# Graph network node update with edge sums, residual MLP and normalization

A Trainium2 kernel in raw Bass, and a series of changes to it. Each change is traced through the code, then its result is given.

The kernel loads edge rows in groups through a ring of `SLOTS` slots. For each batch of groups the vector engine builds one-hot matrices from `local_t`, and the tensor engine uses them to sum edge rows per destination window into `sum_ps`. The scalar engine copies these sums to SBUF, a second matmul with `place` turns them into `turn_ps`, and the vector engine adds them into `agg_t` at bases read on the chip. Pieces of nodes whose sums are complete then pass through two matmuls with a ReLU, a residual and a normalization, interleaved with later batches. Explicit semaphores order the five queues, and a flag raised by `check` selects a general path when the edges do not fit the windows.

## The inputs

The reference program's inputs, by name, type and shape:

~~~text
x: float32 [6250, 128]
src: int32 [106250]
dst: int32 [106250]
edge_attr_128: float32 [106250, 128]
L0_gnn_u: float32 [64, 16]
L0_gnn_W1: float32 [272, 256]
L0_gnn_b1: float32 [256]
L0_gnn_W2: float32 [256, 128]
L0_gnn_b2: float32 [128]
~~~

## The kernel

This version passes the check below. Parts that the changes do not touch are left out, as marked.

~~~python
from contextlib import ExitStack
import concourse.bass as bass
from concourse import mybir
ALU = mybir.AluOpType
ACT = mybir.ActivationFunctionType
AX_X = mybir.AxisListType.X
F32 = mybir.dt.float32
I32 = mybir.dt.int32
P = 128
WIN = 32
R = 3
C = 4
ROWS = 128
TILES = C * R
SPAN = 112
EDGES_WIN = R * ROWS
EDGES_GRP = C * EDGES_WIN
SLOTS = 12
PAIR = 2
BUFFERS = 5
AHEAD = 5
IT = 6
BASE_PITCH = 8
BLOCK = 512
J = BLOCK // P
EPS = 1e-5
GEN_TILES = 10
COMPLETE_AT = [6, 12, 18, 24, 30, 36, 40, 46, 52, 58, 60, 64, 66, 67, 68]
SINGLE0 = 66
LATE_LOAD_AT = [2, 3, 4, 5, 7, 8]
LATE_TURN_STEP = [3, 5, 6]
LATE_SUM_STEP = [5, 6, 7]
def gnn_resnorm_kernel(nc: bass.Bass, x: bass.AP, dst: bass.AP, edges: bass.AP, u: bass.AP,
                       w1: bass.AP, b1: bass.AP, w2: bass.AP, b2: bass.AP, out: bass.AP):
    n_nodes, d = x.shape
    n_edges = edges.shape[0]
    d_glob = u.shape[1]
    hid = w1.shape[1]
    m_chunks = hid // P
    assert d == P and hid % P == 0 and w1.shape[0] == 2 * d + d_glob
    full_grp = n_edges // EDGES_GRP
    rest_edges = n_edges - full_grp * EDGES_GRP
    n_grp = full_grp + 1
    rest_wins, part_edges = divmod(rest_edges, EDGES_WIN)
    rest_rows, rest_tiles = divmod(part_edges, R)
    last_wins = rest_wins + 1
    agg_cols = (n_nodes // BLOCK + 1) * BLOCK
    assert rest_wins < C and 0 < rest_tiles and 0 < rest_rows < ROWS
    pad0 = (n_grp - 1) // WIN * WIN
    assert n_grp <= P and agg_cols >= n_nodes - 1 + SPAN
    n_big = 10
    late0 = n_big * BLOCK
    half = BLOCK // 2
    odd0 = late0 + 3 * half
    odd_nodes = n_nodes - odd0 - 2 * P
# ... lines 56 to 61 left out
    A, B, C_, ODD, E, END = range(n_big, n_pieces)
    LAST = n_big - 1
# ... lines 64 to 70 left out
    def groups(b):
        return range(batch_first[b], batch_first[b + 1])
# ... lines 73 to 96 left out
    with ExitStack() as ctx:
        def sb(name, shape, dt=F32):
            return ctx.enter_context(nc.sbuf_tensor(name, shape, dt))
        def psum(name, shape):
            return ctx.enter_context(nc.psum_tensor(name, shape, F32))
        def sem(name):
            return ctx.enter_context(nc.semaphore(name))
# ... lines 104 to 160 left out
        def rows(n, buffer):
            _, p, j = pieces[n]
            return buffer[0:p, x_slot[n]:x_slot[n] + j]
        def hidden_bank(n, m):
            _, p, j = pieces[n]
            if n < n_big:
                return hid_ps[m][:]
            bank, at = {A: (hid_ps[0], 0), B: (hid_ps[1], 0), C_: (keep_ps[0], 0), ODD: (xt_ps, 0),
                        E: (keep_ps[1], 0), END: ((xt_ps, 2 * P), (keep_ps[1], P))[m]}[n]
            return bank[:, at + m * p * j:at + (m + 1) * p * j]
        def late_cols(n):
            node0, p, j = pieces[n]
            return slice(node0 - late0, node0 - late0 + p * j)
        def part_cols(k):
            return slice(late_cols(late_parts[k][0]).start, late_cols(late_parts[k][-1]).stop)
        def hidden_out(n, m):
            _, p, j = pieces[n]
            to = hid_t[:, n % 2, m] if n < n_big else hid_t_late[:, (n - n_big) % 3, m, 0:p * j]
            return to
        def out_bank(n):
            return {B: hid_ps[0], ODD: hid_ps[0], E: hid_ps[1]}.get(n, out_ps)
        pad_set = sem("pad_set")
        dst_landed = sem("dst_landed")
        bases_landed = sem("bases_landed")
        weights_landed = sem("weights_landed")
        edges_landed = [sem(f"edges_landed{i}") for i in range(SLOTS)]
        x_landed = [sem(f"x_landed{k}") for k in range(len(turns))]
        consts_ready = sem("consts_ready")
        pool_step = sem("pool_step")
        agg_zeroed = sem("agg_zeroed")
        prep = sem("prep")
        local_turned = sem("local_turned")
        local_t_ready = sem("local_t_ready")
        worst_ready = sem("worst_ready")
        worst_turned = sem("worst_turned")
        flag_ready = sem("flag_ready")
        bias_summed = sem("bias_summed")
        bias_ready = sem("bias_ready")
        half_b2_ready = sem("half_b2_ready")
        onehot_ready = sem("onehot_ready")
        group_summed = sem("group_summed")
        batch_copied = sem("batch_copied")
        batch_turned = sem("batch_turned")
        group_added = sem("group_added")
        rel_ready = sem("rel_ready")
        rel_turned = sem("rel_turned")
        rel_t_ready = sem("rel_t_ready")
# ... lines 208 to 233 left out
        gen_zeroed = sem("gen_zeroed")
        gen_x_landed = sem("gen_x_landed")
        gen_x_turned = sem("gen_x_turned")
        gen_x_t_ready = sem("gen_x_t_ready")
        gen_hidden_summed = sem("gen_hidden_summed")
        gen_hidden_ready = sem("gen_hidden_ready")
        gen_out_summed = sem("gen_out_summed")
        gen_xb_ready = sem("gen_xb_ready")
        gen_y_ready = sem("gen_y_ready")
        gen_stats_ready = sem("gen_stats_ready")
        gen_moments_ready = sem("gen_moments_ready")
        gen_std_ready = sem("gen_std_ready")
        gen_rstd_ready = sem("gen_rstd_ready")
        gen_normalized = sem("gen_normalized")
        gen_stored = sem("gen_stored")
        PREP_BASE_F, PREP_LOCAL, PREP_EXTREME, PREP_VIOL, PREP_WORST_ROW = 2, 3, 4, 5, 6
        rel_at, spread_at, worst_at = (slice(n * P, n * P + n_grp) for n in range(3))
        n_weights = 7
        per_bank = BLOCK // n_grp
        turned_to = [xt_ps, hid_ps[0]]
        assert per_bank * len(turned_to) >= TILES
        WORST_STEP = out_step[1] - 2
        CHECK0 = WORST_STEP - 4
        assert out_step[0] < WORST_STEP and CHECK0 >= 0
        n_stores = 2 + (n_pieces - n_big) + 1
        block = ctx.enter_context(nc.Block())
        @block.sync
        def _(sp):
            dst_full = dst[0:full_grp * EDGES_GRP].rearrange("(g c e) -> g c e", c=C, e=EDGES_WIN)
            sp.dma_start(dst_rows[0:pad0], dst_full[0:pad0]).then_inc(dst_landed, 16)
            def load_group(g):
                slot = g % SLOTS
                if g >= SLOTS:
                    sp.wait_ge(group_summed, g - SLOTS + 1)
                if g < full_grp:
                    sp.dma_start(edge_ring[0:ROWS, slot].rearrange("p (c r) f -> p c (r f)", c=C),
                                 edges[g * EDGES_GRP:(g + 1) * EDGES_GRP, :]
                                 .rearrange("(c p r) f -> p c (r f)", c=C, p=ROWS)).then_inc(edges_landed[slot], 16)
                    return
                at = g * EDGES_GRP
                for c in range(rest_wins):
                    sp.dma_start(edge_ring[0:ROWS, slot, c * R:(c + 1) * R].rearrange("p r f -> p (r f)"),
                                 edges[at:at + EDGES_WIN, :].rearrange("(p r) f -> p (r f)", r=R)
                                 ).then_inc(edges_landed[slot], 16)
# ... lines 278 to 287 left out
            def load_x(n):
                node0, p, j = pieces[n]
                sp.dma_start(rows(n, x_all).rearrange("p j f -> p (j f)"),
                             x[node0:node0 + p * j, :].rearrange("(p j) f -> p (j f)", j=j)
                             ).then_inc(x_landed[n], 16)
            def load_x_late(k):
                n = A + k
                landed = x_landed[n_big + min(k // 2, 2)]
                if n == ODD:
                    for r0, r1 in ((0, odd_cut), (odd_cut, odd_nodes)):
                        sp.dma_start(x_all[r0:r1, x_slot[n]], x[odd0 + r0:odd0 + r1, :]).then_inc(landed, 16)
                    return
                node0, p, j = pieces[n]
                sp.dma_start(rows(n, x_all).rearrange("p j f -> p (j f)"),
                             x[node0:node0 + p * j, :].rearrange("(p j) f -> p (j f)", j=j)).then_inc(landed, 16)
            load_group(0)
            sp.wait_ge(pad_set, 1)
            sp.dma_start(dst_rows[pad0:full_grp], dst_full[pad0:full_grp]).then_inc(dst_landed, 16)
            sp.dma_start(dst_rows[full_grp:n_grp].rearrange("g c e -> g (c e)")[:, 0:rest_edges],
                         dst[full_grp * EDGES_GRP:n_edges].rearrange("(o e) -> o e", o=1)).then_inc(dst_landed, 16)
# ... lines 308 to 313 left out
            def store(n0, n1):
                node0, p, j = pieces[n0]
                nodes = sum(pieces[n][1] * pieces[n][2] for n in range(n0, n1))
                src = x_all[0:p, x_slot[n0]:x_slot[n0] + (n1 - n0) * j].rearrange("p (n j) f -> p n (j f)", j=j)
                to = out[node0:node0 + nodes, :].rearrange("(n p j) f -> p n (j f)", p=p, j=j)
                cut = p if p == P else odd_cut
                sp.dma_start(to[0:cut], src[0:cut]).then_inc(stored, 16)
                if cut < p:
                    sp.dma_start(to[cut:p], src[cut:p]).then_inc(stored, 16)
            def wait_scaled(n):
                if n in pool_scaled:
                    sp.wait_ge(late_normalized, n - pool_scaled.start + 1)
                else:
                    sp.wait_ge(normalized, sum(m not in pool_scaled for m in range(n + 1)))
# ... lines 328 to 367 left out
        def _(pool):
# ... lines 369 to 372 left out
            nc.gpsimd.iota(iota[:], [[1, BLOCK]], base=0, channel_multiplier=0,
                           allow_small_or_imprecise_dtypes=True).then_inc(consts_ready, 1)
            nc.gpsimd.memset(ident[:], 0.0).then_inc(consts_ready, 1)
            pool.wait_ge(consts_ready, 2)
            nc.gpsimd.affine_select(out=ident[:], in_=ident[:], compare_op=ALU.not_equal, fill=1.0, base=0,
# ... lines 378 to 387 left out
            def add_half_b2(k):
                pool.wait_ge(x_turned, k + 1)
                for n in turns[k][1]:
                    _, p, j = pieces[n]
                    xn = rows(n, x_all)
                    nc.gpsimd.tensor_tensor(xn, xn, half_b2[0:p].unsqueeze(1).broadcast_to([p, j, d]),
                                            ALU.add).then_inc(xb_ready, 1)
            def scale_rows(n):
                _, p, j = pieces[n]
                pool.wait_ge(rstd_ready, n + 1)
                for slot in range(x_slot[n], x_slot[n] + j):
                    last = nc.gpsimd.tensor_scalar(x_all[0:p, slot], x_all[0:p, slot], mean_var[0:p, slot, 0:1],
                                                   rstd[0:p, slot:slot + 1], ALU.subtract, ALU.mult)
                last.then_inc(late_normalized, 1)
            for b in range(scale_step[END] + 1):
                for k, (turn_step, _) in enumerate(turns):
# ... lines 404 to 409 left out
        def _(act):
            nc.scalar.preload_act_table(ACT.Sqrt)
            loads = [
                (w1_x[:], w1[0:d, :]),
                (w1_a[:], w1[d:2 * d, :]),
                (w1_u[:], w1[2 * d:2 * d + d_glob, :]),
                (u_col[:], u[0:1, :].rearrange("o g -> g o")),
                (b1_col[:], b1.rearrange("(m p) -> p m", p=P)),
                (w2_sb[:], w2.rearrange("(m p) f -> p m f", p=P)),
                (b2_rows[:], b2.rearrange("(o f) -> o f", o=1).broadcast_to([P, d])),
            ]
            assert len(loads) == n_weights
            act.dma_start(base_row[0:1, 0:n_grp],
                          dst.rearrange("(o e) -> o e", o=1)[:, 0:n_edges:EDGES_GRP],
                          allow_slow_non_contiguous=True).then_inc(bases_landed, 16)
            for to, src in loads:
                act.dma_start(to, src, allow_slow_non_contiguous=True).then_inc(weights_landed, 16)
            lt = local_t[:].rearrange("p (g t) -> p t g", t=TILES)
            t0 = 0
            for n, ps in enumerate(turned_to):
                act.wait_ge(local_turned, n + 1)
                t1 = min(t0 + per_bank, TILES)
                last = nc.scalar.copy(lt[0:ROWS, t0:t1],
                                      ps[0:ROWS, 0:(t1 - t0) * n_grp].rearrange("p (t g) -> p t g", g=n_grp))
                t0 = t1
            last.then_inc(local_t_ready, 1)
            def copy_batch(b):
                k = len(groups(b))
                act.wait_ge(group_summed, batch_first[b + 1])
                if b >= 2:
                    act.wait_ge(batch_turned, b - 1)
                w = C * WIN if b < n_batch - 1 else last_wins * WIN
                nc.scalar.copy(sums[0:w, b % 2, 0:k], sum_ps[0:w, 0:k * d].rearrange("s (k f) -> s k f", k=k)
                               ).then_inc(batch_copied, 1)
            def copy_x_t(k):
                part = turns[k][1]
                act.wait_ge(x_turned, k + 1)
                if 2 <= part[0] < n_big:
                    act.wait_ge(hidden_summed, m_chunks * (part[0] - 1))
                at = 0
                for n in part:
                    _, p, j = pieces[n]
                    to = x_t[:, n % 2] if n < n_big else x_t_late[:, late_cols(n)]
                    last = nc.scalar.copy(to.rearrange("f (p j) -> f j p", j=j),
                                          xt_ps[:, at:at + p * j].rearrange("f (j p) -> f j p", j=j))
                    at += p * j
                last.then_inc(x_t_ready, 1)
            def keep_chunk(m):
                act.wait_ge(late_x_summed, m + 1)
                nc.scalar.copy(x_hid_late[:, m], keep_ps[m][:, 0:2 * half]).then_inc(late_x_kept, 1)
            def relu(n):
                _, p, j = pieces[n]
                for m in range(m_chunks):
                    if n < n_big or n == END:
                        act.wait_ge(hidden_summed, m_chunks * n + m + 1)
                    elif n <= B:
                        act.wait_ge(late_added, m_chunks * (n - A) + m + 1)
                    else:
                        act.wait_ge(hidden_summed, m_chunks * (n + 1))
                    if m == 0 and (2 <= n < n_big or n >= n_big + 3):
                        act.wait_ge(out_summed, n - 1 if n < n_big else n - 2)
                    src = x_hid_late[:, m, late_cols(n)] if A <= n <= B else hidden_bank(n, m)
                    nc.scalar.activation(hidden_out(n, m).rearrange("h (j p) -> h j p", j=j),
                                         src.rearrange("h (p j) -> h j p", j=j), ACT.Relu,
                                         bias=bias[:, m:m + 1]).then_inc(hidden_ready, 1)
            def root(n):
                _, p, _ = pieces[n]
                act.wait_ge(moments_ready, n + 1)
                nc.scalar.activation(rows(n, std), rows(n, mean_var)[:, :, 1], ACT.Sqrt,
                                     bias=eps_col[0:p]).then_inc(std_ready, 1)
            for b in range(n_batch):
                copy_batch(b)
                if b == 0:
                    act.wait_ge(weights_landed, 16 * n_weights)
                    nc.scalar.mul(half_b2[:], b2_rows[:], 0.5).then_inc(half_b2_ready, 1)
                if b == 1:
                    act.wait_ge(bias_summed, 1)
                    for m in range(m_chunks):
                        last = nc.scalar.activation(bias[:, m:m + 1], out_ps[:, m:m + 1], ACT.Identity,
                                                    bias=b1_col[:, m:m + 1])
                    last.then_inc(bias_ready, 1)
                    act.wait_ge(bias_ready, 1)
                for n in range(LAST):
                    if root_step[n] == b:
# ... lines 494 to 508 left out
            root(END)
            act.wait_ge(flag_ready, 1)
            general = act.value_load(flag[0:1, 0:1], min_val=0, max_val=1)
            with act.If(general > 0):
                act.wait_ge(gen_start, 1)
                def gen_piece(n, p):
                    act.wait_ge(gen_x_turned, n + 1)
                    nc.scalar.copy(x_t[:, 0, 0:p], xt_ps[:, 0:p]).then_inc(gen_x_t_ready, 1)
                    for m in range(m_chunks):
                        act.wait_ge(gen_hidden_summed, m_chunks * n + m + 1)
                        nc.scalar.activation(hid_t[:, 0, m, 0:p], hid_ps[m][:, 0:p], ACT.Relu,
                                             bias=bias[:, m:m + 1]).then_inc(gen_hidden_ready, 1)
                    act.wait_ge(gen_moments_ready, n + 1)
                    nc.scalar.activation(std[0:p, 0:1], mean_var[0:p, 0, 1:2], ACT.Sqrt,
                                         bias=eps_col[0:p]).then_inc(gen_std_ready, 1)
# ... lines 524 to 527 left out
        def _(dve):
# ... lines 529 to 533 left out
            dve.wait_ge(consts_ready, 1)
            for n, (g, least) in enumerate(least_at):
                last = nc.vector.tensor_scalar(late_base[:, n:n + 1], row_no[:], g - 0.5, float(least),
                                               ALU.is_gt, ALU.mult)
            last.then_inc(pad_set, 1)
            dve.wait_ge(pad_set, 3)
            nc.vector.tensor_reduce(least_base[:], late_base[:], AX_X, ALU.max).then_inc(pad_set, 1)
            dve.wait_ge(bases_landed, 16)
            nc.vector.tensor_scalar(bases[0:1, :].rearrange("o (k i) -> o k i", i=BASE_PITCH)[:, :, 0:IT],
                                    base_row[0:1, :].rearrange("o (k i) -> o k i", i=IT),
                                    float(n_nodes - 1), 0.0, ALU.min, ALU.max).then_inc(prep, 1)
            dve.wait_ge(dst_landed, 48)
            nc.vector.tensor_copy(base_f[0:n_grp], dst_rows[0:n_grp, :, 0]).then_inc(prep, 1)
            dve.wait_ge(prep, PREP_BASE_F)
            nc.vector.tensor_scalar(rel[0:n_grp], base_f[0:n_grp], base_f[0:n_grp, 0:1], None,
                                    ALU.subtract).then_inc(rel_ready, 1)
            nc.vector.tensor_tensor(local_rows[0:n_grp], dst_rows[0:n_grp],
                                    base_f[0:n_grp].unsqueeze(2).broadcast_to([n_grp, C, EDGES_WIN]),
                                    ALU.subtract).then_inc(prep, 1)
            dve.wait_ge(rel_turned, 1)
            nc.vector.tensor_scalar(rel_t[:, 0:n_grp], out_ps[0:C, rel_at], win_row[:], None,
                                    ALU.subtract).then_inc(rel_t_ready, 1)
            dve.wait_ge(rel_spread, 1)
            nc.vector.tensor_scalar(rel_cols[:], out_ps[:, spread_at], row_no[:], None,
                                    ALU.add).then_inc(rel_cols_ready, 1)
            dve.wait_ge(prep, PREP_LOCAL)
            def make_onehot(b):
                g, k = batch_first[b], len(groups(b))
                if b >= BUFFERS:
                    dve.wait_ge(group_summed, batch_first[b - BUFFERS + 1])
                loc = local_t[0:ROWS, g * TILES:(g + k) * TILES].unsqueeze(2).broadcast_to([ROWS, k * TILES, WIN])
                cols = iota[0:ROWS, 0:WIN].unsqueeze(1).broadcast_to([ROWS, k * TILES, WIN])
                nc.vector.tensor_tensor(onehot[0:ROWS, b % BUFFERS, 0:k * TILES], cols, loc,
                                        ALU.is_equal).then_inc(onehot_ready, 1)
            def make_place(b):
                g, k = batch_first[b], len(groups(b))
                if b >= BUFFERS:
                    dve.wait_ge(batch_turned, b - BUFFERS + 1)
                if k == 1:
                    nc.vector.tensor_scalar(place[:, b % BUFFERS, 0], iota[:, 0:SPAN], rel_cols[:, g:g + 1], None,
                                            ALU.is_equal).then_inc(place_ready, 1)
                else:
                    cols = iota[:, 0:SPAN].unsqueeze(1).broadcast_to([P, k, SPAN])
                    at = rel_cols[:, g:g + k].unsqueeze(2).broadcast_to([P, k, SPAN])
                    nc.vector.tensor_tensor(place[:, b % BUFFERS, 0:k], cols, at, ALU.is_equal).then_inc(place_ready, 1)
            loaded = {}
            def load_bases(k):
                n = min(IT, n_grp - k * IT)
                _, vals = nc.values_load_multi_w_load_instructions(
                    bases[0:1, k * BASE_PITCH:k * BASE_PITCH + n], engines=[mybir.EngineType.DVE],
                    min_val=0, max_val=n_nodes - 1,
                    skip_runtime_bounds_check_because="bases were clamped to the nodes on the chip")
                return vals
            def add_batch(b):
                for i, g in enumerate(groups(b)):
                    if g % IT == 0:
                        loaded["bases"] = load_bases(g // IT)
                    if i == 0:
                        dve.wait_ge(batch_turned, b + 1)
                    if g > 0:
                        dve.wait_ge(group_added, g)
                    to = agg_t[:, bass.ds(loaded["bases"][g % IT], SPAN)]
                    nc.vector.tensor_tensor(to, to, turn_ps[:, i * SPAN:(i + 1) * SPAN],
                                            ALU.add).then_inc(group_added, 1)
            def norm_step(n, step):
# ... lines 599 to 608 left out
                elif step == 1:
                    dve.wait_ge(y_ready, n + 1)
                    for jj in range(j):
                        last = nc.vector.bn_stats(stats_n[:, jj], y_n[:, jj])
                    last.then_inc(stats_ready, 1)
                elif step == 2:
                    dve.wait_ge(stats_ready, n + 1)
                    for jj in range(j):
                        last = nc.vector.bn_aggr(moments_n[:, jj], stats_n[:, jj])
                    last.then_inc(moments_ready, 1)
                elif step == 3:
                    dve.wait_ge(std_ready, n + 1)
                    nc.vector.reciprocal(rstd_n, std_n).then_inc(rstd_ready, 1)
                elif step == 4:
                    dve.wait_ge(rstd_ready, n + 1)
                    for jj in range(j):
                        last = nc.vector.tensor_scalar(y_n[:, jj], y_n[:, jj], moments_n[:, jj, 0:1],
                                                       rstd_n[:, jj:jj + 1], ALU.subtract, ALU.mult)
                    last.then_inc(normalized, 1)
            def add_x_hidden(n):
                dve.wait_ge(hidden_summed, m_chunks * (n + 1))
                if n == A:
                    dve.wait_ge(late_x_kept, m_chunks)
                for m in range(m_chunks):
                    xh = x_hid_late[:, m, late_cols(n)]
                    nc.vector.tensor_tensor(xh, hidden_bank(n, m), xh, ALU.add).then_inc(late_added, 1)
            def check(step):
                if step == 0:
                    nc.vector.tensor_reduce(extreme[0:n_grp, 0], local_rows[0:n_grp], AX_X, ALU.max)
                elif step == 1:
                    nc.vector.tensor_reduce(extreme[0:n_grp, 1], local_rows[0:n_grp], AX_X, ALU.min).then_inc(prep, 1)
                elif step == 2:
                    dve.wait_ge(prep, PREP_EXTREME)
                    dve.wait_ge(pad_set, 4)
                    nc.vector.tensor_scalar(viol[0:n_grp, 0], extreme[0:n_grp, 0], float(WIN - 1), None, ALU.subtract)
                    nc.vector.tensor_scalar(viol[0:n_grp, 1], extreme[0:n_grp, 1], -1.0, None, ALU.mult)
                    nc.vector.tensor_scalar(viol[0:n_grp, 2], base_f[0:n_grp], -1.0, least_base[0:n_grp],
                                            ALU.mult, ALU.add)
                    nc.vector.tensor_scalar(viol[0:n_grp, 3], base_f[0:n_grp], float(n_nodes - 1), None,
                                            ALU.subtract)
                    nc.vector.tensor_scalar(viol[0:n_grp, 4], rel[0:n_grp], float(SPAN - WIN), None, ALU.subtract)
                    nc.vector.tensor_scalar(viol[0:n_grp, 5], rel[0:n_grp], -1.0, None, ALU.mult).then_inc(prep, 1)
                    dve.wait_ge(prep, PREP_VIOL)
                    nc.vector.tensor_reduce(worst[0:n_grp], viol[0:n_grp].rearrange("g v c -> g (v c)"), AX_X,
                                            ALU.max).then_inc(worst_ready, 1)
                elif step == 3:
                    dve.wait_ge(worst_turned, 1)
                    nc.vector.tensor_reduce(worst_row[0:1], out_ps[0:1, worst_at], AX_X,
                                            ALU.max).then_inc(prep, 1)
                    dve.wait_ge(prep, PREP_WORST_ROW)
                    nc.vector.tensor_scalar(flag[0:1], worst_row[0:1], 0.0, None, ALU.is_gt).then_inc(flag_ready, 1)
            dve.wait_ge(local_t_ready, 1)
            make_onehot(0)
            dve.wait_ge(rel_cols_ready, 1)
            make_place(0)
            make_onehot(1)
            dve.wait_ge(agg_zeroed, 1)
            for b in range(n_batch):
                if b == WORST_STEP + 1:
                    check(3)
                for n in (A, B):
                    if hidden_step[n] == b:
                        add_x_hidden(n)
                add_batch(b)
                for m in range(made_by[b - 1] if b > 0 else 2, made_by[b]):
                    make_onehot(m)
                    make_place(m - 1)
# ... lines 676 to 694 left out
            with dve.If(general > 0):
                dve.wait_ge(gen_start, 1)
                nc.vector.memset(agg_t[:], 0.0).then_inc(gen_zeroed, 1)
                dve.wait_ge(gen_zeroed, 1)
                def gen_match(tiles, tile_rows, t0, rel_count, tiles_before, adds_before):
                    for t in range(tiles):
                        dve.wait_ge(gen_tile_used, tiles_before + t - 1)
                        nc.vector.tensor_scalar(gen_onehot[0:tile_rows, t % 2], iota[0:tile_rows],
                                                gen_rel[0:tile_rows, t0 + t:t0 + t + 1], None,
                                                ALU.is_equal).then_inc(gen_onehot_ready, 1)
                    dve.wait_ge(gen_tile_used, tiles_before + tiles)
                    nc.vector.tensor_scalar(gen_rel[0:tile_rows, t0:t0 + tiles], gen_rel[0:tile_rows, t0:t0 + tiles],
                                            -float(BLOCK), None, ALU.add).then_inc(gen_rel_ready, 1)
                    dve.wait_ge(gen_rel_ready, rel_count)
                    dve.wait_ge(gen_added, adds_before)
                def gen_add(nb):
                    at = agg_t[:, bass.ds(nb * BLOCK, BLOCK)]
                    nc.vector.tensor_tensor(at, at, sum_ps[:, :], ALU.add).then_inc(gen_added, 1)
# ... lines 713 to 716 left out
                for nb in range(gen_blocks):
# ... lines 718 to 721 left out
                    nc.vector.tensor_scalar(gen_rel[0:gen_rest, GEN_TILES:], gen_rel[0:gen_rest, GEN_TILES:],
                                            -float(BLOCK), None, ALU.add).then_inc(gen_rel_ready, 1)
                    dve.wait_ge(gen_rel_ready, nb + 2)
                    gen_add(nb)
# ... lines 726 to 734 left out
                def gen_piece(n, p, loads):
# ... lines 736 to 746 left out
                    dve.wait_ge(gen_stats_ready, n + 1)
                    nc.vector.bn_aggr(mean_var[0:p, 0], stats[0:p, 0]).then_inc(gen_moments_ready, 1)
                    dve.wait_ge(gen_std_ready, n + 1)
                    nc.vector.reciprocal(rstd[0:p, 0:1], std[0:p, 0:1]).then_inc(gen_rstd_ready, 1)
                    dve.wait_ge(gen_rstd_ready, n + 1)
                    nc.vector.tensor_scalar(y_n, y_n, mean_var[0:p, 0, 0:1], rstd[0:p, 0:1],
                                            ALU.subtract, ALU.mult).then_inc(gen_normalized, 1)
                with dve.Fori(0, gen_x) as n:
                    gen_piece(n, P, 1)
                gen_piece(gen_x, gen_odd, 2)
        @block.tensor
        def _(pe):
            pe.wait_ge(consts_ready, 4)
            pe.wait_ge(rel_ready, 1)
            nc.tensor.transpose(out_ps[0:C, rel_at], rel[0:n_grp, :], ident[0:n_grp, 0:n_grp]).then_inc(rel_turned, 1)
            pe.wait_ge(rel_t_ready, 1)
            nc.tensor.matmul(out_ps[:, spread_at], to_window[:], rel_t[:, 0:n_grp], start=True,
                             stop=True).then_inc(rel_spread, 1)
            pe.wait_ge(prep, PREP_LOCAL)
            for t in range(TILES):
                c, r = divmod(t, R)
                ps, col = turned_to[t // per_bank], t % per_bank
                last = nc.tensor.transpose(ps[0:ROWS, col * n_grp:(col + 1) * n_grp], local_rows[0:n_grp, c, r::R],
                                           ident[0:n_grp, 0:n_grp])
                if col == per_bank - 1 or t == TILES - 1:
                    last.then_inc(local_turned, 1)
            def sum_group(b, i, g):
                slot, bank = g % SLOTS, sum_ps[:, i * d:(i + 1) * d]
                pe.wait_ge(edges_landed[slot], 16 * (g // SLOTS + (1 if g < full_grp else rest_wins + 3)))
                for r in range(R):
                    for c in range(C if g < full_grp else last_wins):
                        whole = g < full_grp or c < rest_wins
                        p = ROWS if whole else rest_rows + (r < rest_tiles)
                        last = nc.tensor.matmul(bank[c * WIN:(c + 1) * WIN],
                                                onehot[0:p, b % BUFFERS, i * TILES + c * R + r],
                                                edge_ring[0:p, slot, c * R + r],
                                                start=(r == 0), stop=(r == R - 1))
                last.then_inc(group_summed, 1)
            def sum_batch(b):
                pe.wait_ge(onehot_ready, b + 1)
                for i, g in enumerate(groups(b)):
                    sum_group(b, i, g)
            def turn_batch(b):
                pe.wait_ge(batch_copied, b + 1)
                pe.wait_ge(place_ready, b + 1)
                if b > 0:
                    pe.wait_ge(group_added, batch_first[b])
                w = C * WIN if b < n_batch - 1 else last_wins * WIN
                for i in range(len(groups(b))):
                    last = nc.tensor.matmul(turn_ps[:, i * SPAN:(i + 1) * SPAN], sums[0:w, b % 2, i],
                                            place[0:w, b % BUFFERS, i], start=True, stop=True)
                last.then_inc(batch_turned, 1)
            def turn_x(k):
                part = turns[k][1]
# ... lines 801 to 808 left out
                for n in part:
                    _, p, j = pieces[n]
                    for jj in range(j):
                        last = nc.tensor.transpose(xt_ps[:, at:at + p], x_all[0:p, x_slot[n] + jj], ident[0:p, 0:p])
                        at += p
                last.then_inc(x_turned, 1)
            def sum_x_kept():
                pe.wait_ge(x_t_ready, turned_at[A] + 1)
                for m in range(m_chunks):
                    nc.tensor.matmul(keep_ps[m][:, 0:2 * half], w1_x[:, m * P:(m + 1) * P], x_t_late[:, part_cols(0)],
                                     start=True, stop=True).then_inc(late_x_summed, 1)
            def sum_x_late(n, m, clear):
                nc.tensor.matmul(hidden_bank(n, m), w1_x[:, m * P:(m + 1) * P], x_t_late[:, late_cols(n)],
                                 start=clear, stop=False, skip_group_check=True)
            def sum_hidden_x(n):
                pe.wait_ge(x_t_ready, turned_at[n] + 1)
                if n > 0:
                    pe.wait_ge(hidden_ready, m_chunks * n)
                for m in range(m_chunks):
                    nc.tensor.matmul(hidden_bank(n, m), w1_x[:, m * P:(m + 1) * P], x_t[:, n % 2],
                                     start=True, stop=False)
            def sum_hidden_a(n):
                node0, p, j = pieces[n]
                pe.wait_ge(group_added, complete_at[n])
                if A <= n <= B:
                    pe.wait_ge(hidden_ready, m_chunks * n_big)
                for m in range(m_chunks):
                    if n == END:
                        pe.wait_ge(hidden_ready, m_chunks * (ODD + m + 1))
                    nc.tensor.matmul(hidden_bank(n, m), w1_a[:, m * P:(m + 1) * P], agg_t[:, node0:node0 + p * j],
                                     start=A <= n <= B, stop=True, skip_group_check=n > B).then_inc(hidden_summed, 1)
            def sum_out(n):
                _, p, j = pieces[n]
                if 0 < n <= A:
                    pe.wait_ge(y_ready, n)
                elif n in (B, E):
                    pe.wait_ge(late_added, m_chunks * (1 if n == B else 2))
                elif n > A:
                    pe.wait_ge(y_ready, {C_: A, ODD: B, END: C_}[n] + 1)
                if n == 1:
                    pe.wait_ge(flag_ready, 1)
                pe.wait_ge(hidden_ready, m_chunks * (n + 1))
                for jj in range(j):
                    for m in range(m_chunks):
                        last = nc.tensor.matmul(out_bank(n)[0:p, jj * d:(jj + 1) * d],
                                                hidden_out(n, m)[:, jj * p:(jj + 1) * p],
                                                w2_sb[:, m], start=(m == 0), stop=(m == m_chunks - 1))
                last.then_inc(out_summed, 1)
            pe.wait_ge(local_t_ready, 1)
            for b in range(n_batch):
                sum_batch(b)
                for n in range(n_pieces):
                    if n < n_big and hidden_x_step[n] == b:
                        sum_hidden_x(n)
                    if hidden_step[n] == b:
                        sum_hidden_a(n)
                for n in range(END):
                    if out_step[n] == b and n not in range(B, E):
                        sum_out(n)
                turn_batch(b)
                for n in range(B, E):
                    if out_step[n] == b:
                        sum_out(n)
                if b == 1:
                    pe.wait_ge(weights_landed, 16 * n_weights)
                    for m in range(m_chunks):
                        last = nc.tensor.matmul(out_ps[:, m:m + 1], w1_u[:, m * P:(m + 1) * P], u_col[:],
                                                start=True, stop=True)
                    last.then_inc(bias_summed, 1)
                if b == WORST_STEP:
                    pe.wait_ge(worst_ready, 1)
                    pe.wait_ge(y_ready, 1)
                    nc.tensor.transpose(out_ps[0:1, worst_at], worst[0:n_grp, 0:1],
                                        ident[0:n_grp, 0:n_grp]).then_inc(worst_turned, 1)
                for k, (turn_step, _) in enumerate(turns):
                    if turn_step == b:
# ... lines 885 to 898 left out
                if b == last_x_step:
                    pe.wait_ge(x_t_ready, len(turns))
                    sum_x_late(ODD, 0, True)
                    sum_x_late(ODD, 1, False)
# ... lines 903 to 907 left out
            with pe.If(general > 0):
# ... lines 909 to 929 left out
                def gen_piece(n, p, loads):
                    pe.wait_ge(gen_x_landed, 16 * n + 16 * loads)
                    nc.tensor.transpose(xt_ps[:, 0:p], x_all[0:p, 0], ident[0:p, 0:p]).then_inc(gen_x_turned, 1)
                    pe.wait_ge(gen_x_t_ready, n + 1)
                    for m in range(m_chunks):
# ... lines 935 to 939 left out
                    for m in range(m_chunks):
                        last = nc.tensor.matmul(out_ps[0:p, 0:d], hid_t[:, 0, m, 0:p], w2_sb[:, m],
                                                start=(m == 0), stop=(m == m_chunks - 1))
                    last.then_inc(gen_out_summed, 1)
                with pe.Fori(0, gen_x) as n:
                    gen_piece(n, P, 1)
                gen_piece(gen_x, gen_odd, 2)
_INS = ["x", "dst", "edge_attr_128", "L0_gnn_u", "L0_gnn_W1", "L0_gnn_b1", "L0_gnn_W2", "L0_gnn_b2"]
def kernel(**inputs):
# ... lines 949 to 954 left out
    for name in _INS:
        a = _np.ascontiguousarray(inputs[name])
        arrays[f"in_{name}_dram"] = a
        args.append(nc.dram_tensor(f"in_{name}_dram", a.shape, _mybir.dt.from_np(a.dtype), kind="ExternalInput").ap())
    shape = _np.shape(inputs["x"])
    args.append(nc.dram_tensor("out_0_dram", shape, _mybir.dt.float32, kind="ExternalOutput").ap())
# ... lines 961 to 964 left out
~~~

## The check

Each version is built for the chip and then run in the instruction-level simulator with its race detector on. The run must end, and the outputs must be finite and agree with the reference within bounds. A version can fail by a data race (a PSUM bank conflict among them), a semaphore race, a deadlock, NaN or inf, wrong values, a read of memory that it has not written, or a refusal by the build. The simulator fills memory that was never written with NaN and refuses most reads of bytes that still belong to an earlier tile.

## Change 1, to the kernel above

~~~diff
--- before.py
+++ after.py
@@ -30,6 +30,8 @@
 LATE_LOAD_AT = [2, 3, 4, 5, 7, 8]
 LATE_TURN_STEP = [3, 5, 6]
 LATE_SUM_STEP = [5, 6, 7]
+LATE_OUT_STEP = [31, 33, 34, 36, 36, 37]
+BEFORE_TURN = (0, 3)
 def gnn_resnorm_kernel(nc: bass.Bass, x: bass.AP, dst: bass.AP, edges: bass.AP, u: bass.AP,
                        w1: bass.AP, b1: bass.AP, w2: bass.AP, b2: bass.AP, out: bass.AP):
     n_nodes, d = x.shape
@@ -189,6 +191,7 @@
         pool_step = sem("pool_step")
         agg_zeroed = sem("agg_zeroed")
         prep = sem("prep")
+        local_made = sem("local_made")
         local_turned = sem("local_turned")
         local_t_ready = sem("local_t_ready")
         worst_ready = sem("worst_ready")
@@ -246,12 +249,11 @@
         gen_rstd_ready = sem("gen_rstd_ready")
         gen_normalized = sem("gen_normalized")
         gen_stored = sem("gen_stored")
-        PREP_BASE_F, PREP_LOCAL, PREP_EXTREME, PREP_VIOL, PREP_WORST_ROW = 2, 3, 4, 5, 6
+        PREP_BASE_F, PREP_EXTREME, PREP_VIOL, PREP_WORST_ROW = 2, 3, 4, 5
         rel_at, spread_at, worst_at = (slice(n * P, n * P + n_grp) for n in range(3))
         n_weights = 7
-        per_bank = BLOCK // n_grp
-        turned_to = [xt_ps, hid_ps[0]]
-        assert per_bank * len(turned_to) >= TILES
+        turned_to = [xt_ps, hid_ps[0], hid_ps[1], keep_ps[0]]
+        assert R * n_grp <= BLOCK and len(turned_to) == C
         WORST_STEP = out_step[1] - 2
         CHECK0 = WORST_STEP - 4
         assert out_step[0] < WORST_STEP and CHECK0 >= 0
@@ -425,14 +427,10 @@
             for to, src in loads:
                 act.dma_start(to, src, allow_slow_non_contiguous=True).then_inc(weights_landed, 16)
             lt = local_t[:].rearrange("p (g t) -> p t g", t=TILES)
-            t0 = 0
-            for n, ps in enumerate(turned_to):
-                act.wait_ge(local_turned, n + 1)
-                t1 = min(t0 + per_bank, TILES)
-                last = nc.scalar.copy(lt[0:ROWS, t0:t1],
-                                      ps[0:ROWS, 0:(t1 - t0) * n_grp].rearrange("p (t g) -> p t g", g=n_grp))
-                t0 = t1
-            last.then_inc(local_t_ready, 1)
+            for c, ps in enumerate(turned_to):
+                act.wait_ge(local_turned, c + 1)
+                nc.scalar.copy(lt[0:ROWS, c * R:(c + 1) * R],
+                               ps[0:ROWS, 0:R * n_grp].rearrange("p (r g) -> p r g", g=n_grp)).then_inc(local_t_ready, 1)
             def copy_batch(b):
                 k = len(groups(b))
                 act.wait_ge(group_summed, batch_first[b + 1])
@@ -547,16 +545,17 @@
             dve.wait_ge(prep, PREP_BASE_F)
             nc.vector.tensor_scalar(rel[0:n_grp], base_f[0:n_grp], base_f[0:n_grp, 0:1], None,
                                     ALU.subtract).then_inc(rel_ready, 1)
-            nc.vector.tensor_tensor(local_rows[0:n_grp], dst_rows[0:n_grp],
-                                    base_f[0:n_grp].unsqueeze(2).broadcast_to([n_grp, C, EDGES_WIN]),
-                                    ALU.subtract).then_inc(prep, 1)
+            for c in range(C):
+                nc.vector.tensor_tensor(local_rows[0:n_grp, c], dst_rows[0:n_grp, c],
+                                        base_f[0:n_grp, c:c + 1].broadcast_to([n_grp, EDGES_WIN]),
+                                        ALU.subtract).then_inc(local_made, 1)
             dve.wait_ge(rel_turned, 1)
             nc.vector.tensor_scalar(rel_t[:, 0:n_grp], out_ps[0:C, rel_at], win_row[:], None,
                                     ALU.subtract).then_inc(rel_t_ready, 1)
             dve.wait_ge(rel_spread, 1)
             nc.vector.tensor_scalar(rel_cols[:], out_ps[:, spread_at], row_no[:], None,
                                     ALU.add).then_inc(rel_cols_ready, 1)
-            dve.wait_ge(prep, PREP_LOCAL)
+            dve.wait_ge(local_made, C)
             def make_onehot(b):
                 g, k = batch_first[b], len(groups(b))
                 if b >= BUFFERS:
@@ -657,7 +656,7 @@
                                             ALU.max).then_inc(prep, 1)
                     dve.wait_ge(prep, PREP_WORST_ROW)
                     nc.vector.tensor_scalar(flag[0:1], worst_row[0:1], 0.0, None, ALU.is_gt).then_inc(flag_ready, 1)
-            dve.wait_ge(local_t_ready, 1)
+            dve.wait_ge(local_t_ready, C)
             make_onehot(0)
             dve.wait_ge(rel_cols_ready, 1)
             make_place(0)
@@ -759,17 +758,15 @@
             pe.wait_ge(consts_ready, 4)
             pe.wait_ge(rel_ready, 1)
             nc.tensor.transpose(out_ps[0:C, rel_at], rel[0:n_grp, :], ident[0:n_grp, 0:n_grp]).then_inc(rel_turned, 1)
+            for c in range(C):
+                pe.wait_ge(local_made, c + 1)
+                for r in range(R):
+                    last = nc.tensor.transpose(turned_to[c][0:ROWS, r * n_grp:(r + 1) * n_grp],
+                                               local_rows[0:n_grp, c, r::R], ident[0:n_grp, 0:n_grp])
+                last.then_inc(local_turned, 1)
             pe.wait_ge(rel_t_ready, 1)
             nc.tensor.matmul(out_ps[:, spread_at], to_window[:], rel_t[:, 0:n_grp], start=True,
                              stop=True).then_inc(rel_spread, 1)
-            pe.wait_ge(prep, PREP_LOCAL)
-            for t in range(TILES):
-                c, r = divmod(t, R)
-                ps, col = turned_to[t // per_bank], t % per_bank
-                last = nc.tensor.transpose(ps[0:ROWS, col * n_grp:(col + 1) * n_grp], local_rows[0:n_grp, c, r::R],
-                                           ident[0:n_grp, 0:n_grp])
-                if col == per_bank - 1 or t == TILES - 1:
-                    last.then_inc(local_turned, 1)
             def sum_group(b, i, g):
                 slot, bank = g % SLOTS, sum_ps[:, i * d:(i + 1) * d]
                 pe.wait_ge(edges_landed[slot], 16 * (g // SLOTS + (1 if g < full_grp else rest_wins + 3)))
@@ -854,7 +851,7 @@
                                                 hidden_out(n, m)[:, jj * p:(jj + 1) * p],
                                                 w2_sb[:, m], start=(m == 0), stop=(m == m_chunks - 1))
                 last.then_inc(out_summed, 1)
-            pe.wait_ge(local_t_ready, 1)
+            pe.wait_ge(local_t_ready, C)
             for b in range(n_batch):
                 sum_batch(b)
                 for n in range(n_pieces):
~~~

The change makes and transposes local_rows one window at a time, with local_made counting the parts, four banks in turned_to and local_t_ready rising to C. Two things are to be checked: whether the renumbered PREP_EXTREME, PREP_VIOL and PREP_WORST_ROW equal the increments that prep still receives, and whether every bank in turned_to is copied to local_t before other work writes that bank.

`prep` loses one increment, because the four subtractions that now make `local_rows` increment `local_made`. What remains, in vector program order, is the clamped `bases` (1), `base_f` (2), the minimum in `check(1)` (3), the last `viol` column (4) and `worst_row` (5). `PREP_EXTREME, PREP_VIOL, PREP_WORST_ROW` at 3, 4, 5 name exactly these. The vector engine's wait on the dropped count became `dve.wait_ge(local_made, C)`, four increments for four parts.

Bank c takes three transposes in `R * n_grp` columns, at most 512 by the assert, before `local_turned` reaches c + 1. The scalar engine copies those columns to tiles 3c to 3c + 2, so 4 × 3 = 12 tiles are filled. Each copy adds 1, so `local_t_ready` at 4 means all four banks were read. `pe.wait_ge(local_t_ready, C)` stands ahead of the batch loop, and the one matmul between the transposes and it writes `out_ps`.

The vector engine issues all four parts before `dve.wait_ge(rel_turned, 1)`, and the `rel` transpose precedes the `local_made` waits, so no circle forms.

Verdict: it passes the check.

Result: the version passed the check.

## Change 2, to the kernel above

This one passes the check and is taken as given; later changes start from it.

~~~diff
--- before.py
+++ after.py
@@ -12,7 +12,7 @@
 C = 4
 ROWS = 128
 TILES = C * R
-SPAN = 112
+SPAN = P
 EDGES_WIN = R * ROWS
 EDGES_GRP = C * EDGES_WIN
 SLOTS = 12
@@ -252,7 +252,7 @@
         per_bank = BLOCK // n_grp
         turned_to = [xt_ps, hid_ps[0]]
         assert per_bank * len(turned_to) >= TILES
-        WORST_STEP = out_step[1] - 2
+        WORST_STEP = out_step[1] - 1
         CHECK0 = WORST_STEP - 4
         assert out_step[0] < WORST_STEP and CHECK0 >= 0
         n_stores = 2 + (n_pieces - n_big) + 1
~~~

## Change 3, on top of change 2

~~~diff
--- before.py
+++ after.py
@@ -425,14 +425,10 @@
             for to, src in loads:
                 act.dma_start(to, src, allow_slow_non_contiguous=True).then_inc(weights_landed, 16)
             lt = local_t[:].rearrange("p (g t) -> p t g", t=TILES)
-            t0 = 0
-            for n, ps in enumerate(turned_to):
-                act.wait_ge(local_turned, n + 1)
-                t1 = min(t0 + per_bank, TILES)
-                last = nc.scalar.copy(lt[0:ROWS, t0:t1],
-                                      ps[0:ROWS, 0:(t1 - t0) * n_grp].rearrange("p (t g) -> p t g", g=n_grp))
-                t0 = t1
-            last.then_inc(local_t_ready, 1)
+            for c, ps in enumerate(turned_to):
+                act.wait_ge(local_turned, c + 1)
+                nc.scalar.copy(lt[0:ROWS, c * R:(c + 1) * R],
+                               ps[0:ROWS, 0:R * n_grp].rearrange("p (r g) -> p r g", g=n_grp)).then_inc(local_t_ready, 1)
             def copy_batch(b):
                 k = len(groups(b))
                 act.wait_ge(group_summed, batch_first[b + 1])
~~~

The change makes the scalar engine copy R tiles from each bank of turned_to into local_t and increment local_t_ready after every copy. Two things are to be checked: whether the copies together fill all TILES tiles of local_t from the columns where the transposes put them, and whether a wait for local_t_ready at 1 covers every copy that make_onehot and the tensor queue rely on.

`turned_to` holds two banks, `xt_ps` and `hid_ps[0]`, so the new loop runs for c = 0 and c = 1. Its destinations are `lt[0:ROWS, 0:3]` and `lt[0:ROWS, 3:6]`, six of the TILES = 12 tiles of each group. The replaced loop went on to `t1 = min(t0 + per_bank, TILES)`; the new one leaves tiles 6 to 11 unfilled. The sources are wrong too: the assert makes `per_bank` at least 6, so tiles 3 to 5 lie in `xt_ps`, while the second copy takes tiles `per_bank` onward from `hid_ps[0]`.

`local_t_ready` now rises to 2, and `dve.wait_ge(local_t_ready, 1)` covers only the first copy, so the second is unordered against `make_onehot(0)`. That is a further fault, but its effect depends on when the second copy falls.

`make_onehot(0)`, the first reader, takes `local_t[0:ROWS, g * TILES:(g + k) * TILES]`, all 12 tiles of each group. Half of them are unwritten under any timing, so this read meets memory that was never written.

Verdict: it reads memory that it has not written, or goes out of bounds.

Result: the version read memory that it had not written, or went out of bounds.

~~~text
RuntimeError: Attempt to read data for sbuf tensor local_t (id: 12) accessed memory that's partially uninitialized
~~~

## Change 4, on top of change 2

~~~diff
--- before.py
+++ after.py
@@ -657,7 +657,7 @@
                                             ALU.max).then_inc(prep, 1)
                     dve.wait_ge(prep, PREP_WORST_ROW)
                     nc.vector.tensor_scalar(flag[0:1], worst_row[0:1], 0.0, None, ALU.is_gt).then_inc(flag_ready, 1)
-            dve.wait_ge(local_t_ready, 1)
+            dve.wait_ge(local_t_ready, C)
             make_onehot(0)
             dve.wait_ge(rel_cols_ready, 1)
             make_place(0)
~~~

The change raises the vector engine's wait on local_t_ready ahead of make_onehot(0) from 1 to C. Two things are to be checked: whether the scalar engine's copy loop increments local_t_ready C times in all, and whether everything those increments depend on can finish before the vector engine issues make_onehot(0).

The scalar loop runs over the two banks of `turned_to`, and `last.then_inc(local_t_ready, 1)` stands after the loop body. `last` is then the second copy, so the loop adds 1 in all. The vector engine now asks for C = 4, three more than the loop gives.

What that one increment depends on does finish. The vector engine raises `prep` to `PREP_LOCAL` = 3 ahead of the new wait, the tensor queue makes its 12 transposes, `local_turned` reaches 2 and both copies run. `local_t_ready` then rests at 1, and the vector engine stops at `dve.wait_ge(local_t_ready, C)` with `make_onehot(0)` unissued.

The tensor queue passes `pe.wait_ge(local_t_ready, 1)`, enters `sum_batch(0)` and waits for `onehot_ready` at 1, which is 0. So `group_summed` stays 0. The scalar engine, past its loop, waits for it in `copy_batch(0)`, and `load_group(12)` waits for it at 1. Every queue's progress leads back to a one-hot that the vector engine cannot issue: a deadlock.

Verdict: it deadlocks.

Result: the version deadlocked.

~~~text
DeadlockException: Deadlock detected!
simulate(): machine quiescent with 13 timeline(s) still parked — deadlock:
  The program has branches, so an instruction said to be still to come may never run.
  Core 0: DVE is stuck at I-716 (TensorTensor, kernel.py:566): local_t_ready (Sem134) is 1 and must be >= 4. Everything found on this core that adds to it has run; ACT I-371 (TensorCopy, kernel.py:432) is the last in program order.
  Core 0: SP is stuck at I-78 (DMACopy, kernel.py:269): group_summed (Sem142) is 0 and must be >= 1. PE I-2000 (Matmult, kernel.py:780) would add 1, but comes 12 instructions after I-1988, where PE is stuck; 69 more instructions would add to it.
  Core 0: ACT is stuck
~~~
